# A change to a kernel

A Trainium2 kernel in Tile for eight cores. Each change is traced through the code before it is run; then its result is given, and at the end why.

## The inputs

From the reference program:

~~~python
kernel_name = 'mk_xattn_ffn_d1_seqx_r2_340537'
~~~

The reference program's inputs, by name, type and shape, before any split over the cores:

~~~text
x: bfloat16 [8, 512, 2048]
ctx_4096: bfloat16 [8, 512, 2048]
L0_ffn_W: bfloat16 [2048, 2048]
L0_ffn_bias: bfloat16 [2048]
L0_ffn_A: bfloat16 [16, 16, 2048]
L0_ffn_Bf: bfloat16 [16, 2048, 16]
L0_ffn_coeffs: bfloat16 [16]
L0_ffn_scales: bfloat16 [16]
~~~

## The kernel

This version passes the check below.

~~~python
import numpy as np
import concourse.bass as bass
import concourse.tile as tile
from concourse import mybir
from concourse.libnrt import (
    PhysicalAddress,
    get_dma_mask_from_physical,
    logical_to_physical_core_id,
)
BF = mybir.dt.bfloat16
FH = mybir.dt.float16
F32 = mybir.dt.float32
OP = mybir.AluOpType
ACT = mybir.ActivationFunctionType
ENG = mybir.EngineType
GROUPS = [list(range(8))]
P = 128
CORES = ("core_a", "core_b", "hbm")
def input_shard_spec():
    return {
        "x": (CORES, None, None),
        "ctx_4096": (CORES, None, None),
        "L0_ffn_W": (CORES, None),
        "L0_ffn_Bf": (None, CORES, None),
    }
def _bases():
    s = 1 / np.sqrt(512.0)
    ks = np.concatenate([[256], np.arange(1, 256)])[None, :]
    cyc, odd = 2 * np.pi * ks / 512, 2 * np.pi * (2 * np.arange(256)[None, :] + 1) / 1024
    j = np.arange(256)[:, None]
    h = np.where(j == 0, 0.5, 1.0)
    FC, FS, NC, NS = (s * f(w * (j - 255.5)) for w in (cyc, odd) for f in (np.cos, np.sin))
    KC, KS, KN, KM = (s * f(w * j) * h for w in (cyc, odd) for f in (np.cos, np.sin))
    FC[:, 0] = 0
    KS[:, 0] = 0
    KS[0, 0] = 0.5
    dc = np.zeros((256, 128))
    dc[:, 0] = h[:, 0] / 1024
    last = np.zeros((128, 128))
    last[0, 0] = 0.5
    wr = np.where(ks.T == 256, 1.0, 2.0)
    t = np.arange(256)[None, :] + 0.5
    IC, IS = wr * np.cos(cyc.T * t), -wr * np.sin(cyc.T * t)
    IC[0] = 0
    HC, HS = np.cos(odd.T * t), -np.sin(odd.T * t)
    fold = lambda m: m.reshape(2, 128, -1).transpose(1, 0, 2).reshape(128, -1)
    fwd = np.concatenate([fold(m) for m in (FC, FS, KC, KS, dc)] + [last] + [fold(m) for m in (KN, KM, NC, NS)], 1)
    GC = IC / 2
    GC[0] = 1
    inv = np.concatenate([fold(m) for m in (IC, IS, GC, IS / 2, HC, HS)], 1)
    eye = np.eye(128)
    eyes = np.concatenate([eye, eye, eye, -eye], 1)
    return (a.astype(np.float16) for a in (fwd, inv, eyes))
def kernel(tc, ins, outs):
    nc = tc.nc
    x, ctx = ins["x"], ins["ctx_4096"]
    W, A, Bf = ins["L0_ffn_W"], ins["L0_ffn_A"], ins["L0_ffn_Bf"]
    out = outs[0]
    fwd_np, inv_np, eyes_np = _bases()
    fwd_d = nc.inline_tensor(fwd_np, name="fwd_basis")
    inv_d = nc.inline_tensor(inv_np, name="inv_basis")
    eyes_d = nc.inline_tensor(eyes_np, name="eyes")
    NFW = fwd_np.shape[1]
    land = nc.dram_tensor("land", [3, 7, P * 1024], BF)
    turned = nc.dram_tensor("turned", [512, 2048], FH)
    from contextlib import ExitStack
    with ExitStack() as es:
        pool = lambda name, bufs=1, **k: es.enter_context(tc.sbuf_pool(name=name, bufs=bufs, **k))
        const = pool("const")
        keep = pool("keep")
        small = pool("small", 4)
        mids = ExitStack()
        mpool = lambda name, bufs: mids.enter_context(tc.sbuf_pool(name=name, bufs=bufs))
        mid, dbl, tri, quad = mpool("mid", 1), mpool("dbl", 2), mpool("tri", 3), mpool("quad", 4)
        ps = es.enter_context(tc.psum_pool(name="ps", bufs=2))
        xt = keep.tile([P, 4, 2048], BF, name="xt")
        x2 = xt[:].bitcast(FH)
        wall = keep.tile([P, 8, 16, 256], FH, name="wall")
        wmine = keep.tile([P, 16, 256], FH, name="wmine")
        fwd = const.tile([P, NFW], FH, name="fwd")
        inv = const.tile([P, 6, 2, 256], FH, name="inv")
        eyes = const.tile([P, 512], FH, name="eyes")
        vl = const.tile([P, 2048], BF, name="vl")
        eyeb = const.tile([P, P], BF, name="eyeb")
        bt = const.tile([P, 2, 256], FH, name="bt")
        eps = const.tile([P, 1], F32, name="eps")
        junk = const.tile([P, 1], F32, name="junk")
        avg = const.tile([P, P], FH, name="avg")
        xi = const.tile([P, 2], mybir.dt.int32, name="xi")
        ki = const.tile([P, 2, 4], mybir.dt.int32, name="ki")
        mv1 = const.tile([P, 4, 2], F32, name="mv1")
        rs1 = const.tile([P, 4], F32, name="rs1")
        wa = wall[:, 0:2].rearrange("p a j o -> p (a j o)").bitcast(BF).rearrange("p (i d) -> p i d", i=4)
        mrow = wall[:, 3, 0, :]
        jk = wall[:, 2, 0:8].rearrange("p j o -> p (j o)")
        tt, ts = nc.vector.tensor_tensor, nc.vector.tensor_scalar
        at = bass.IndirectOffsetOnAxis
        order, first_order = ExitStack(), ExitStack()
        order.enter_context(tc.manual_schedule(engines={ENG.PE, ENG.Activation, ENG.DVE}))
        first_order.enter_context(tc.manual_schedule(engines={ENG.Pool, ENG.SP}))
        nc.vector.memset(eps[:], 1e-5)
        nc.vector.memset(avg[:], -1 / 2048.0)
        nc.scalar.activation(junk[:], eps[:], ACT.Sqrt)
        nc.gpsimd.iota(xi[:], pattern=[[-P, 2]], base=511, channel_multiplier=-1)
        for j in range(2):
            nc.sync.dma_start(out=xt[:, j, :], in_=x[0, j * P : (j + 1) * P, :])
            last_x = nc.gpsimd.indirect_dma_start(out=xt[:, 2 + j, :], out_offset=None, in_=x[0], in_offset=at(ap=xi[:, j : j + 1], axis=0))
        nc.gpsimd.iota(ki[:], pattern=[[-P * 4, 2], [1, 4]], base=1020, channel_multiplier=-4)
        kts = []
        def load_ctx(c):
            kt = dbl.tile([P, 4, 512], BF, name="kt")
            first = nc.sync.dma_start(out=kt[:, 0:2, :], in_=ctx[0, 255:511, c * 512 : (c + 1) * 512].rearrange("(j p) f -> p j f", p=P))
            for j in range(2):
                nc.gpsimd.indirect_dma_start(
                    out=kt[:, 2 + j, :],
                    out_offset=None,
                    in_=ctx[0].rearrange("r (c f) -> (r c) f", c=4),
                    in_offset=at(ap=ki[:, j, c : c + 1], axis=0),
                )
            nc.sync.dma_start(out=vl[:, c * 512 : (c + 1) * 512], in_=ctx[0, 511, c * 512 : (c + 1) * 512].partition_broadcast(P))
            kts.append(kt)
            return first
        load_ctx(0)
        nc.gpsimd.dma_start(out=fwd[:, 0:2432], in_=fwd_d[:, 0:2432])
        nc.gpsimd.dma_start(out=inv[:, 0:2], in_=inv_d[:, 0:1024].rearrange("p (m t f) -> p m t f", m=2, t=2))
        tc.add_manual_dep(
            load_ctx(1).ins,
            last_x.ins.name,
            mybir.DependencyInfo(mybir.DependencyClass.Sync, mybir.DependencyReason.DATA),
            reason="x first",
        )
        nc.gpsimd.dma_start(out=fwd[:, 2432:NFW], in_=fwd_d[:, 2432:NFW])
        bfl = wall[:, 3, 2:4, :].bitcast(BF)
        cw = small.tile([P, 2, 2], BF, name="cw", bufs=1)
        wv = small.tile([P, 2], F32, name="wv", bufs=1)
        def load_weights():
            nc.sync.dma_start(out=eyes[:], in_=eyes_d[:, :])
            nc.sync.dma_start(out=wa[:, 0:2, :], in_=W[:, :].rearrange("(h p) d -> p h d", p=P))
            for h in range(2):
                nc.sync.dma_start(
                    out=bfl[:, h, :].rearrange("p (e r) -> p e r", e=16),
                    in_=Bf[:, h * P : (h + 1) * P, :].rearrange("e o r -> o e r"),
                )
                for i, nm in enumerate(("L0_ffn_coeffs", "L0_ffn_scales")):
                    src = ins[nm][h * 8 : (h + 1) * 8].unsqueeze(1).unsqueeze(2).to_broadcast([8, 16, 1])
                    nc.sync.dma_start(out=cw[:, h, i : i + 1], in_=src)
            nc.sync.dma_start(out=wa[:, 2:4, :], in_=A[:, :, :].rearrange("e r d -> (e r) d").rearrange("(h p) d -> p h d", p=P))
            nc.sync.dma_start(out=inv[:, 2:6], in_=inv_d[:, 1024:3072].rearrange("p (m t f) -> p m t f", m=4, t=2))
        FC, FS, KC, KS, KN, KM, NC, NS = range(8)
        fb = lambda m, t, f: fwd[:, m * 512 + (m >= 4) * 384 + t * 256 + f * P :][:, 0:P]
        IC, IS, GC, GS, HC, HS = range(6)
        vl2 = vl[:].bitcast(FH)
        def dft(dst, m, src, extra=(), tag="a"):
            for f in range(2):
                out = ps.tile([P, 512], F32, name="dftps", tag=tag, bufs=4 if tag == "a" else 2)
                mms = [(fb(m, t, f), src[:, t, :]) for t in range(2)] + (list(extra) if f == 0 else [])
                for i, (a, b) in enumerate(mms):
                    nc.tensor.matmul(out[:], lhsT=a, rhs=b, start=(i == 0), stop=(i == len(mms) - 1))
                nc.scalar.copy(dst[:, f, :], out[:])
        KF, K, QF, Q, S = ([None] * 4 for _ in range(5))
        def k_fold(c, eng, parts=range(3)):
            cs = slice(c * 512, (c + 1) * 512)
            kt = kts[c]
            if 0 in parts:
                KF[c] = dbl.tile([P, 2, 512], FH, name="ke"), kt[:, 0:2, :].bitcast(FH)
            ke, ko = KF[c]
            if 0 in parts:
                eng.tensor_tensor(out=ke[:], in0=kt[:, 0:2, :], in1=kt[:, 2:4, :], op=OP.add)
            if 1 in parts:
                eng.tensor_tensor(out=ko, in0=kt[:, 0:2, :], in1=kt[:, 2:4, :], op=OP.subtract)
                if c:
                    eng.tensor_copy(ko[0:1, 0, :], vl2[0:1, cs])
            if 2 in parts:
                eng.tensor_tensor(out=ke[:], in0=ke[:], in1=vl2[:, cs].unsqueeze(1).to_broadcast([P, 2, 512]), op=OP.subtract)
        def k_cyc(c, parts=(0, 1)):
            ke, ko = KF[c]
            if 0 in parts:
                K[c] = tri.tile([P, 4, 512], FH, name="kc"), tri.tile([P, 4, 512], FH, name="ks")
                dft(K[c][0][:, 0:2], KC, ke)
            if 1 in parts:
                const_part = [(fwd[:, 2048 + t * P : 2176 + t * P], ke[:, t, :]) for t in range(2)]
                if c == 0:
                    const_part.append((fwd[0:1, 2304:2432], vl2[0:1, 0:512]))
                dft(K[c][1][:, 0:2], KS, ko, const_part)
        def k_odd(c):
            (ke, ko), (kc, ks) = KF[c], K[c]
            dft(kc[:, 2:4], KN, ke)
            dft(ks[:, 2:4], KM, ko)
        def q_norm(c, later=False):
            cs = slice(c * 512, (c + 1) * 512)
            xn = dbl.tile([P, 4, 512], FH, name="xn")
            QF[c] = dbl.tile([P, 2, 512], FH, name="qe"), xn
            def tile(j):
                ts(out=xn[:, j, :], in0=xt[:, j, cs], scalar1=mv1[:, j, 0:1], scalar2=rs1[:, j : j + 1], op0=OP.subtract, op1=OP.mult)
            parts = [lambda j=j: tile(j) for j in range(4)]
            if later:
                return parts
            for f in parts:
                f()
        def q_pair(c):
            qe, xn = QF[c]
            tt(out=qe[:], in0=xn[:, 0:2, :], in1=xn[:, 2:4, :], op=OP.add)
            tt(out=xn[:, 0:2, :], in0=xn[:, 0:2, :], in1=xn[:, 2:4, :], op=OP.subtract)
        def q_dft(c):
            qe, qo = QF[c]
            Q[c] = qc, qs = mid.tile([P, 2, 512], FH, name="qc"), mid.tile([P, 2, 512], FH, name="qs")
            dft(qc[:], FC, qe)
            dft(qs[:], FS, qo[:, 0:2, :])
        def cross(c, meanwhile=()):
            (qc, qs), (kc, ks) = Q[c], K[c]
            S[c] = s = mid.tile([P, 2, 2, 512], FH, name="S")
            tt(out=s[:, 0], in0=qc[:], in1=kc[:, 0:2], op=OP.mult)
            for f in meanwhile[:2]:
                f()
            tt(out=s[:, 1], in0=qs[:], in1=kc[:, 0:2], op=OP.mult)
            for f in meanwhile[2:]:
                f()
            tt(out=qc[:], in0=qc[:], in1=ks[:, 0:2], op=OP.mult)
            tt(out=qs[:], in0=qs[:], in1=ks[:, 0:2], op=OP.mult)
            tt(out=s[:, 1], in0=qc[:], in1=s[:, 1], op=OP.subtract)
            tt(out=s[:, 0], in0=s[:, 0], in1=qs[:], op=OP.add)
        scs, eos = {}, {}
        def corr(c, ct):
            cp = ps.tile([P, 2, 256], F32, name="cp", tag="corr")
            for m in range(2):
                for f in range(2):
                    nc.tensor.matmul(cp[:, m, :], lhsT=S[c][:, m, f, ct * P : (ct + 1) * P], rhs=inv[:, IC + m, f, :], start=(f == 0), stop=(f == 1))
            eo = dbl.tile([P, 2, 256], F32, name="eo")
            nc.scalar.copy(eo[:], cp[:])
            eos[c, ct] = eo
        def corr_sum(c, ct, eng=nc.gpsimd):
            eo = eos[c, ct]
            sc = quad.tile([P, 2, 257], F32, name="sc")
            scs[c, ct] = sc
            flat = sc[:].rearrange("p a b -> p (a b)")
            pool_tt = eng.tensor_tensor
            pool_tt(out=flat[:, 1:256], in0=eo[:, 0, 0:255], in1=eo[:, 1, 0:255], op=OP.add)
            pool_tt(out=flat[:, 257:512], in0=eo[:, 0, 1:256], in1=eo[:, 1, 1:256], op=OP.subtract)
            pool_tt(out=flat[:, 512:513], in0=eo[:, 0, 255:256], in1=eo[:, 1, 255:256], op=OP.add)
            pool_tt(out=flat[:, 0:1], in0=eo[:, 0, 0:1], in1=eo[:, 1, 0:1], op=OP.subtract)
        wns = {}
        def top(c, cts):
            m8 = [small.tile([P, 2, 8], F32, name=nm) for nm in ("m8", "n8")]
            nm = small.tile([P, 2, 2], F32, name="nm")
            ws = []
            for i, ct in enumerate(cts):
                ex = quad.tile([P, 2, 256], FH, name="ex")
                rest = dbl.tile([P, 2, 256], F32, name="rest")
                wns[c, ct] = ex, nm[:, 1, i : i + 1]
                ws.append((i, scs[c, ct][:, :, 0:256], ex, rest))
            for i, cp, ex, rest in ws:
                nc.vector.max(out=m8[0][:, i, :], in_=cp)
            ts(out=nm[:, 0, :], in0=m8[0][:, :, 0], scalar1=-1.0, scalar2=None, op0=OP.mult)
            for i, cp, ex, rest in ws:
                nc.scalar.activation(ex[:], cp, ACT.Exp, bias=nm[:, 0, i : i + 1], scale=1.0)
            for i, cp, ex, rest in ws:
                nc.vector.match_replace(out=rest[:], in_to_replace=m8[0][:, i, :], in_values=cp, imm_value=-3.0e38)
            for i, cp, ex, rest in ws:
                nc.vector.max(out=m8[1][:, i, :], in_=rest[:])
            for i, cp, ex, rest in ws:
                nc.vector.scalar_tensor_tensor(out=ex[:], in0=cp, scalar=m8[1][:, i, 3:4], in1=ex[:], op0=OP.is_ge, op1=OP.mult, accum_out=nm[:, 1, i : i + 1])
            nc.vector.reciprocal(nm[:, 1, :], nm[:, 1, :])
        def top_scale(c, ct, eng=None):
            ex, nm = wns[c, ct]
            if eng:
                eng.tensor_scalar(out=ex[:], in0=ex[:], scalar1=nm, scalar2=None, op0=OP.mult)
            else:
                nc.scalar.mul(ex[:], ex[:], nm)
        WF = [None] * 4
        def w_fold(c, ct):
            if ct == 0:
                WF[c] = mid.tile([P, 4, 512], FH, name="wf")
            wn = wns[c, ct][0]
            wp = ps.tile([P, 4, P], F32, name="wp", tag="corr")
            for t in range(2):
                o2 = wp[:, 2 * t : 2 * t + 2, :]
                for h in range(2):
                    nc.tensor.matmul(o2, lhsT=wn[:, h, t * P : (t + 1) * P], rhs=eyes[:, h * 256 : (h + 1) * 256], start=(h == 0), stop=(h == 1))
            nc.scalar.copy(WF[c][:, :, ct * P : (ct + 1) * P], wp[:])
        WS = [None] * 4
        def w_dft(c, parts=range(4)):
            wfr = WF[c][:].rearrange("p (t e) c -> p e t c", e=2)
            if 0 in parts:
                new = (lambda nm: mid.tile([P, 4, 512], FH, name=nm)) if c != 2 else (lambda nm: dbl.tile([P, 4, 512], FH, name="xn"))
                WS[c] = new("wc"), new("ws")
            wc, ws = WS[c]
            other = "a" if c < 3 else "conv"
            for i in parts:
                cs = slice(i // 2 * 2, i // 2 * 2 + 2)
                dft((wc, ws)[i % 2][:, cs], (FC, FS, NC, NS)[i], wfr[:, i % 2], tag=other if i % 2 else "a")
        PR = [None] * 4
        def conv_mul(c):
            (kc, ks), (wc, ws) = K[c], WS[c]
            pr = mid.tile([P, 4, 512], FH, name="pr")[:] if c < 3 else mid.tile([P, 2, 2, 512], FH, name="S")[:].rearrange("p a b f -> p (a b) f")
            PR[c] = pr, kc
            for h in (slice(0, 4),) if c < 3 else (slice(0, 2), slice(2, 4)):
                tt(out=pr[:, h], in0=kc[:, h], in1=wc[:, h], op=OP.mult)
                tt(out=kc[:, h], in0=kc[:, h], in1=ws[:, h], op=OP.mult)
                tt(out=wc[:, h], in0=ks[:, h], in1=wc[:, h], op=OP.mult)
                tt(out=ws[:, h], in0=ks[:, h], in1=ws[:, h], op=OP.mult)
                tt(out=kc[:, h], in0=kc[:, h], in1=wc[:, h], op=OP.subtract)
                tt(out=pr[:, h], in0=pr[:, h], in1=ws[:, h], op=OP.add)
        def const_slot(c):
            nc.scalar.copy(PR[c][0][0:1, 0, :], K[c][1][0:1, 0, :])
        cvs, evs, uvs = {}, {}, {}
        def conv(c, i):
            t, o = divmod(i, 2)
            re, im = PR[c]
            cv = cvs[c, i] = ps.tile([P, 512], F32, name="cv", tag="conv")
            g, h = ((HS, im), (GC, re)) if o == 0 else ((HC, re), (GS, im))
            mms = [(inv[:, m, f, t * P : (t + 1) * P], src[:, f + (2 if m >= HC else 0), :]) for m, src in (g, h) for f in (1, 0)]
            for k, (a, b) in enumerate(mms):
                nc.tensor.matmul(cv[:], lhsT=a, rhs=b, start=(k == 0), stop=(k == len(mms) - 1))
        def conv_out(c, i, eng=None):
            t, o = divmod(i, 2)
            if o == 0:
                evs[c, t] = mid.tile([P, 2, 512], FH, name="ev")
            ev = evs[c, t]
            nc.scalar.copy(ev[:, o, :], cvs[c, i][:])
            if o == 1:
                eng = eng or nc.gpsimd
                uv = uvs[c, t] = mid.tile([P, 2, 512], FH, name="uv")
                eng.tensor_tensor(out=uv[:, 0, :], in0=ev[:, 0, :], in1=ev[:, 1, :], op=OP.add)
                eng.tensor_tensor(out=uv[:, 1, :], in0=ev[:, 0, :], in1=ev[:, 1, :], op=OP.subtract)
        def residual(c, t, eng):
            both = slice(t, t + 3, 2)
            cs = slice(c * 512, (c + 1) * 512)
            eng.tensor_tensor(out=x2[:, both, cs], in0=uvs[c, t][:], in1=xt[:, both, cs], op=OP.add)
        def w_small():
            for g in range(2):
                pt = ps.tile([P, 2, P], BF, name="pt", tag="conv")
                for h in range(2):
                    nc.tensor.transpose(pt[:, h, :], bfl[:, h, g * P : (g + 1) * P], eyeb[:])
                nc.scalar.mul(bt[:, g, :].rearrange("p (h q) -> p h q", h=2), pt[:], wv[:, g : g + 1])
        def w_eff(j):
            pw = ps.tile([P, 2, 256], F32, name="pw", tag="conv")
            for k in range(2):
                ds = slice((j + k) * P, (j + k + 1) * P)
                for g in range(2):
                    nc.tensor.matmul(pw[:, k, :], lhsT=wa[:, 2 + g, ds], rhs=bt[:, g, :], start=(g == 0), stop=False)
                for h in range(2):
                    nc.tensor.matmul(pw[:, k, h * P : (h + 1) * P], lhsT=wa[:, h, ds], rhs=eyes[:, 0:P], start=False, stop=(h == 1))
            nc.scalar.copy(wmine[:, j : j + 2, :], pw[:])
        def w_centre():
            pm = ps.tile([P, 256], F32, name="pm", tag="conv")
            for j in range(16):
                nc.tensor.matmul(pm[:], lhsT=avg[:], rhs=wmine[:, j, :], start=(j == 0), stop=(j == 15))
            return lambda: nc.scalar.copy(mrow, pm[:])
        def w_subtract(j, eng):
            eng.tensor_tensor(out=wmine[:, j : j + 4, :], in0=wmine[:, j : j + 4, :], in1=mrow.unsqueeze(1).to_broadcast([P, 4, 256]), op=OP.add)
        gathers = ExitStack()
        def w_gather():
            cc = gathers.enter_context(tc.collective(replica_groups=GROUPS, shared_outs=[wall[:]], sems=1))
            inc = cc.remote_dma_broadcast_einops(
                wall[:].rearrange("p r j o -> p r (j o)"),
                wmine[:].rearrange("p j o -> p (j o)"),
                remote_sem=cc.sems[0],
                repeat="R p f -> S p R f",
            )
            return lambda: cc.wait_inc(cc.sems[0], inc, acquire=[wall[:]])
        xT = lambda l: wmine[:, (l % 2) * 8 : (l % 2) * 8 + 8, :].rearrange("p a (b q) -> p (a b) q", b=2)
        def transp(l, j0, n):
            tp = ps.tile([P, n, P], FH, name="tp", tag="corr")
            for j in range(n):
                nc.tensor.transpose(tp[:, j, :], x2[:, l, (j0 + j) * P : (j0 + j + 1) * P], eyes[:, 0:P])
            nc.scalar.copy(xT(l)[:, j0 : j0 + n, :], tp[:])
        new_fp = lambda n=1024: [ps.tile([P, 512], F32, name="fp", tag="a", bufs=4) for _ in range(-(-n // 512))]
        def turn(c, t):
            rows = turned[384 - t * P : 512 - t * P, c * 512 : (c + 1) * 512]
            nc.sync.dma_start(out=rows, in_=x2[:, 2 + t, c * 512 : (c + 1) * 512])
            if c == 3:
                nc.gpsimd.indirect_dma_start(out=x2[:, 2 + t, :], out_offset=None, in_=turned[:, :], in_offset=at(ap=xi[:, t : t + 1], axis=0))
        def ffn(fp, l, o0, js, n=1024):
            w = min(n, 512)
            for o in range(0, n, 512):
                r = (o0 + o) // 256
                for j in js:
                    nc.tensor.matmul(
                        fp[o // 512][:, 0:w].rearrange("p (r o) -> p r o", o=256),
                        lhsT=xT(l)[:, j, :],
                        rhs=wall[:, r : r + w // 256, j, :],
                        start=(j == 0),
                        stop=(j == 15),
                    )
        def double_last(c, eng=None):
            cs = slice(c * 512, (c + 1) * 512)
            if eng:
                eng.tensor_scalar(out=vl2[:, cs], in0=vl[:, cs], scalar1=2.0, scalar2=None, op0=OP.mult)
            else:
                nc.scalar.mul(vl2[:, cs], vl[:, cs], 2.0)
        double_last(0)
        sm = small.tile([P, 2], F32, name="sm")
        nc.scalar.activation(jk, xt[:, 2, :], ACT.Square, accum_out=sm[:, 1:2])
        nc.scalar.activation(jk, xt[:, 2, :], ACT.Identity, accum_out=sm[:, 0:1])
        load_weights()
        for j in (0, 1, 3):
            st = small.tile([P, 4, 6], F32, name="st")
            for c in range(4):
                nc.vector.bn_stats(out=st[:, c, :], in_=xt[:, j, c * 512 : (c + 1) * 512])
            nc.vector.bn_aggr(out=mv1[:, j, :], in_=st[:])
        ts(out=sm[:], in0=sm[:], scalar1=1 / 2048.0, scalar2=None, op0=OP.mult)
        nc.vector.tensor_copy(mv1[:, 2, 0:1], sm[:, 0:1])
        tt(out=mv1[:, 2, 1:2], in0=sm[:, 0:1], in1=sm[:, 0:1], op=OP.mult)
        tt(out=mv1[:, 2, 1:2], in0=sm[:, 1:2], in1=mv1[:, 2, 1:2], op=OP.subtract)
        nc.scalar.activation(rs1[:], mv1[:, :, 1], ACT.Sqrt, bias=eps[:], scale=1.0)
        nc.scalar.activation(junk[:], eps[:], ACT.Exp)
        for part in (0, 2, 1):
            k_fold(0, nc.gpsimd, [part])
        nc.vector.reciprocal(rs1[:], rs1[:])
        q_norm(0)
        q_pair(0)
        warm = ps.tile([P, 512], F32, name="warm", tag="conv")
        for i in range(32):
            nc.tensor.matmul(warm[:], lhsT=avg[:], rhs=xt[:, i // 12, (i % 4) * 512 : (i % 4 + 1) * 512], start=True, stop=True)
        k_cyc(0, [0])
        q_dft(0)
        k_cyc(0, [1])
        double_last(1)
        k_fold(1, nc.gpsimd)
        cross(0, q_norm(1, True))
        q_pair(1)
        k_odd(0)
        corr(0, 0)
        corr_sum(0, 0, nc.vector)
        corr(0, 1)
        corr_sum(0, 1)
        load_ctx(2)
        nc.vector.tensor_copy(eyeb[:], eyes[:, 0:P])
        tt(out=wv[:], in0=cw[:, :, 0], in1=cw[:, :, 1], op=OP.mult)
        q_dft(1)
        top(0, (0, 1))
        k_cyc(1)
        corr(0, 2)
        corr_sum(0, 2)
        corr(0, 3)
        corr_sum(0, 3)
        def two(f, c, i, *a):
            f(c, i, *a)
            f(c, i + 1, *a)
        w_small()
        k_odd(1)
        double_last(2, nc.vector)
        k_fold(2, nc.gpsimd)
        for j in range(0, 10, 2):
            w_eff(j)
        two(top_scale, 0, 0, nc.vector)
        for j in range(10, 16, 2):
            w_eff(j)
        cross(1)
        two(corr, 1, 0)
        two(corr_sum, 1, 0)
        load_ctx(3)
        q_norm(2)
        q_pair(2)
        top(0, (2, 3))
        two(w_fold, 0, 0)
        q_dft(2)
        two(corr, 1, 2)
        two(corr_sum, 1, 2)
        mean_out = w_centre()
        top(1, (0, 1))
        double_last(3)
        two(top_scale, 0, 2)
        mean_out()
        for j in range(0, 16, 4):
            w_subtract(j, nc.vector if j == 12 else nc.gpsimd)
        gathered = w_gather()
        k_fold(3, nc.gpsimd)
        k_cyc(2)
        two(w_fold, 0, 2)
        w_dft(0)
        two(top_scale, 1, 0)
        two(w_fold, 1, 0)
        cross(2)
        two(corr, 2, 0)
        two(corr_sum, 2, 0)
        q_norm(3)
        q_pair(3)
        k_odd(2)
        conv_mul(0)
        const_slot(0)
        two(conv, 0, 0)
        two(conv_out, 0, 0)
        top(1, (2, 3))
        q_dft(3)
        two(corr, 2, 2)
        two(corr_sum, 2, 2)
        residual(0, 0, nc.gpsimd)
        turn(0, 0)
        two(conv, 0, 2)
        top(2, (0, 1))
        two(top_scale, 1, 2)
        k_cyc(3)
        two(w_fold, 1, 2)
        two(conv_out, 0, 2)
        residual(0, 1, nc.gpsimd)
        turn(0, 1)
        two(top_scale, 2, 0)
        w_dft(1, [0, 1])
        cross(3)
        top(2, (2, 3))
        w_dft(1, [2, 3])
        gathered()
        gathers.close()
        fps = [new_fp()]
        transp(0, 0, 4)
        two(w_fold, 2, 0)
        two(corr, 3, 0)
        two(corr_sum, 3, 0)
        two(top_scale, 2, 2)
        ffn(fps[0], 0, 0, range(4))
        two(corr, 3, 2)
        two(corr_sum, 3, 2)
        two(w_fold, 2, 2)
        conv_mul(1)
        w_dft(2, [0, 1])
        top(3, (0, 1))
        w_dft(2, [2, 3])
        const_slot(1)
        two(conv, 1, 0)
        two(conv_out, 1, 0)
        residual(1, 0, nc.gpsimd)
        turn(1, 0)
        top(3, (2, 3))
        k_odd(3)
        two(top_scale, 3, 0, nc.vector)
        two(top_scale, 3, 2, nc.vector)
        two(conv, 1, 2)
        two(conv_out, 1, 2)
        residual(1, 1, nc.gpsimd)
        turn(1, 1)
        conv_mul(2)
        two(w_fold, 3, 0)
        two(w_fold, 3, 2)
        w_dft(3)
        transp(0, 4, 4)
        const_slot(2)
        two(conv, 2, 0)
        two(conv_out, 2, 0)
        nc.scalar.activation(junk[:], wns[3, 3][1], ACT.Sqrt)
        ffn(fps[0], 0, 0, range(4, 8))
        residual(2, 0, nc.gpsimd)
        turn(2, 0)
        conv_mul(3)
        two(conv, 2, 2)
        first_order.close()
        bias = vl
        nc.sync.dma_start(out=bias[:], in_=ins["L0_ffn_bias"][:].partition_broadcast(P))
        stats = {}
        def rstd2(l, cs):
            if l not in stats:
                stats[l] = small.tile([P, 4, 6], F32, name="st2"), small.tile([P, 4], F32, name="mv2")
            st, mv = stats[l]
            for c in cs:
                nc.vector.bn_stats(out=st[:, c, :], in_=x2[:, l, c * 512 : (c + 1) * 512])
            if 3 in cs:
                nc.vector.bn_aggr(out=mv[:, 0:2], in_=st[:])
                nc.scalar.activation(mv[:, 3:4], mv[:, 1:2], ACT.Sqrt, bias=eps[:], scale=1.0)
                nc.vector.reciprocal(mv[:, 3:4], mv[:, 3:4])
        def add_bias(l, c0, n):
            cs = slice(c0 * 512, (c0 + n) * 512)
            tt(out=x2[:, l, cs], in0=x2[:, l, cs], in1=bias[:, cs], op=OP.add)
        pieces = [(l, o0, 1024) for l in range(2) for o0 in (0, 1024)] + [(2, 0, 512), (2, 512, 512), (2, 1024, 512), (2, 1536, 512), (3, 0, 512), (3, 512, 512), (3, 1024, 512), (3, 1536, 256), (3, 1792, 256)]
        def finish(ob, k, fp):
            l, o0, n = pieces[k]
            for o in range(0, n, 512):
                w = min(n, 512)
                nc.vector.scalar_tensor_tensor(
                    out=ob[:, o : o + w],
                    in0=fp[o // 512][:, 0:w],
                    scalar=stats[l][1][:, 3:4],
                    in1=x2[:, l, o0 + o : o0 + o + w],
                    op0=OP.mult,
                    op1=OP.add,
                )
        rstd2(0, range(2))
        rstd2(1, range(2))
        conv_out(2, 2)
        conv_out(2, 3, nc.vector)
        residual(2, 1, nc.vector)
        turn(2, 1)
        fps.append(new_fp())
        ffn(fps[1], 0, 1024, range(4))
        const_slot(3)
        two(conv, 3, 0)
        transp(0, 8, 4)
        ffn(fps[1], 0, 1024, range(4, 8))
        ffn(fps[0], 0, 0, range(8, 12))
        ffn(fps[1], 0, 1024, range(8, 12))
        conv_out(3, 0)
        conv_out(3, 1, nc.vector)
        residual(3, 0, nc.vector)
        turn(3, 0)
        rstd2(0, range(2, 4))
        two(conv, 3, 2)
        transp(0, 12, 4)
        add_bias(0, 0, 4)
        conv_out(3, 2)
        conv_out(3, 3, nc.vector)
        residual(3, 1, nc.vector)
        turn(3, 1)
        ffn(fps[0], 0, 0, range(12, 16))
        ob0 = fwd[:, 0:1024].bitcast(BF)
        finish(ob0, 0, fps[0])
        transp(1, 0, 8)
        rstd2(1, [2])
        mids.close()
        fin = pool("fin", 1, reuse_waits="tile")
        lands = []
        for k, (l, o0, n) in enumerate(pieces):
            if k < 3:
                lands.append(land[k].rearrange("r (p o) -> p r o", p=P))
            else:
                lands.append(fin.tile([P, 7, n], BF, name=f"land{k}")[:])
        def finish_cols(cc, k, fp):
            l, o0, n = pieces[k]
            os_ = slice(o0, o0 + n)
            if k == 0:
                ob = ob0
            else:
                ob = fin.tile([P, 1024], BF, name="ob", bufs=4)[:]
                finish(ob, k, fp)
            row = (0, 128, 384, 256)[l]
            ls = slice(row, row + P)
            ld = lands[k]
            for arm in tc.SwitchCoreId([ENG.Pool, ENG.SP], n=128):
                r = arm.logical % 8
                base = arm.logical - r
                phys = lambda q: logical_to_physical_core_id(base + q, arm.node_id_4, trn_type="TRN2")
                if r == 0:
                    if k == 0:
                        cc.wait_entry_barrier(synchronizes=[land[:]] + lands[3:])
                    tot = sum(bin(get_dma_mask_from_physical(phys(q), arm.pa.phys)).count("1") for q in range(1, 8))
                    nc.sync.dma_start(out=out[0, ls, os_], in_=ob[:, 0:n])
                    cc.wait_inc(cc.sems[k], tot, acquire=[ld])
                    nc.sync.dma_start(out=out[1:8, ls, os_].rearrange("r p o -> p r o"), in_=ld)
                else:
                    dp = PhysicalAddress.from_phys(phys(0), node_id=arm.node_id_4)
                    cc.remote_dma(
                        ld[:, r - 1, :],
                        ob[:, 0:n],
                        remote_sem=cc.sems[k],
                        pid=dp.pnc,
                        routing_id=dp.rid,
                        dma_engine_mask=get_dma_mask_from_physical(arm.pa.phys, dp.phys),
                    )
        with tc.collective(replica_groups=GROUPS, shared_outs=[land[:]] + lands[3:], sems=len(pieces)) as cc:
            for k, (l, o0, n) in enumerate(pieces):
                if k == 2:
                    rstd2(1, [3])
                    add_bias(1, 0, 4)
                if l == 0:
                    fp = fps[k]
                    if k == 1:
                        ffn(fp, l, o0, range(12, 16))
                        transp(1, 8, 8)
                else:
                    fp = new_fp(n)
                    ffn(fp, l, o0, range(16), n)
                if o0 == 0 and l in (1, 2):
                    transp(l + 1, 0, 8)
                    transp(l + 1, 8, 8)
                finish_cols(cc, k, fp)
                if o0 == 0 and l in (1, 2):
                    rstd2(l + 1, range(4))
                    add_bias(l + 1, 0, 4)
        order.close()
~~~

## The check

Each version is built for the chip and then run in the instruction-level simulator with its race detector on. The run must end, and the outputs must be finite and agree with the reference within bounds. A version can fail by a data race, a semaphore race, a deadlock, NaN or inf, wrong values, a read of memory that it has not written, or a refusal by the build. The simulator fills memory that was never written with NaN and refuses most reads of bytes that still belong to an earlier tile. Tile gives a tile its slot at its first write; tiles of one tag take their slots in the order in which the code first writes them, while other ready work may be reordered; a deadlock over slots is found when the kernel is built. The race detector takes semaphore waits and drains, with what follows from them, as order. Queue order serves between TensorE's matmuls and transposes, except in the row-tile case below; on another engine it does not order a compute instruction's write after an earlier compute instruction's read, whatever the distance. It also counts as data races, when nothing orders them, two engines on one PSUM bank and 32-partition quadrant, reads included; two matmuls from different row tiles of one tiling mode into one bank and quadrant; and two Pool instructions in which different Q7 cores both read or both write the same 16 partitions, the cores being counted from each operand's start partition. A wait on an engine's compute instruction covers its earlier compute instructions. Most reads of SBUF or PSUM bytes last written under another tensor's name are refused, padding included.

## Change 1, to the kernel above

~~~diff
--- before.py
+++ after.py
@@ -271,7 +271,7 @@
             if ct == 0:
                 WF[c] = mid.tile([P, 4, 512], FH, name="wf")
             wn = wns[c, ct][0]
-            wp = ps.tile([P, 4, P], F32, name="wp", tag="corr")
+            wp = ps.tile([P, 4, P], F32, name="wp", tag="corr" if (c, ct) < (2, 2) else "a", bufs=2 if (c, ct) < (2, 2) else 4)
             for t in range(2):
                 o2 = wp[:, 2 * t : 2 * t + 2, :]
                 for h in range(2):
@@ -360,11 +360,11 @@
             return lambda: cc.wait_inc(cc.sems[0], inc, acquire=[wall[:]])
         xT = lambda l: wmine[:, (l % 2) * 8 : (l % 2) * 8 + 8, :].rearrange("p a (b q) -> p (a b) q", b=2)
         def transp(l, j0, n):
-            tp = ps.tile([P, n, P], FH, name="tp", tag="corr")
+            tp = ps.tile([P, n, P], FH, name="tp", tag="conv" if l else "a" if j0 else "corr", bufs=4 if not l and j0 else 2)
             for j in range(n):
                 nc.tensor.transpose(tp[:, j, :], x2[:, l, (j0 + j) * P : (j0 + j + 1) * P], eyes[:, 0:P])
             nc.scalar.copy(xT(l)[:, j0 : j0 + n, :], tp[:])
-        new_fp = lambda n=1024: [ps.tile([P, 512], F32, name="fp", tag="a", bufs=4) for _ in range(-(-n // 512))]
+        new_fp = lambda n=1024, tag="a": [ps.tile([P, 512], F32, name="fp", tag=tag, bufs=4 if tag == "a" else 2) for _ in range(-(-n // 512))]
         def turn(c, t):
             rows = turned[384 - t * P : 512 - t * P, c * 512 : (c + 1) * 512]
             nc.sync.dma_start(out=rows, in_=x2[:, 2 + t, c * 512 : (c + 1) * 512])
@@ -509,20 +509,23 @@
         two(corr_sum, 3, 0)
         two(top_scale, 2, 2)
         ffn(fps[0], 0, 0, range(4))
+        k_odd(3)
         two(corr, 3, 2)
         two(corr_sum, 3, 2)
         two(w_fold, 2, 2)
         conv_mul(1)
-        w_dft(2, [0, 1])
+        const_slot(1)
+        fps.append(new_fp(tag="corr"))
+        ffn(fps[1], 0, 1024, range(4))
         top(3, (0, 1))
-        w_dft(2, [2, 3])
-        const_slot(1)
+        w_dft(2, [0])
         two(conv, 1, 0)
         two(conv_out, 1, 0)
         residual(1, 0, nc.gpsimd)
         turn(1, 0)
+        w_dft(2, [1])
         top(3, (2, 3))
-        k_odd(3)
+        w_dft(2, [2, 3])
         two(top_scale, 3, 0, nc.vector)
         two(top_scale, 3, 2, nc.vector)
         two(conv, 1, 2)
@@ -579,8 +582,6 @@
         conv_out(2, 3, nc.vector)
         residual(2, 1, nc.vector)
         turn(2, 1)
-        fps.append(new_fp())
-        ffn(fps[1], 0, 1024, range(4))
         const_slot(3)
         two(conv, 3, 0)
         transp(0, 8, 4)
~~~

### Trace

**Step 1. Hunks in order.**
- `w_fold`: `wp` for (2,2), (2,3) and all of c=3 moves from PSUM tag "corr" (2 bufs) to "a" (4 bufs).
- `transp`: l=0, j0=0 stays on "corr"; l=0, j0>0 goes to "a"; l≥1 goes to "conv".
- `new_fp` gains a tag argument.
- `k_odd(3)` moves ahead of `corr(3,2)`; `const_slot(1)` moves up; `fps[1]` is made early on "corr" with its j=0..3 matmuls; `w_dft(2)` is split into [0], [1], [2,3] around `conv(1,0)` and `top(3,(2,3))`.
- The later creation of `fps[1]` and its `range(4)` trip go.

**Step 2. Bank sizes and counts.** `wp` is 4·128·4 = 2048 B. `tp` is 1024 B at n=4 and 2048 B at n=8. Every tag is still one bank per slot: 4+2+2 = 8. The bufs expressions give 4 for "a" and 2 otherwise: `bufs=4 if not l and j0 else 2` matches its tag in all three cases. `(2,0)<(2,2)` and `(2,1)<(2,2)` are true, so those two stay on "corr".

**Step 3. Does "corr" lock up under `fps[1]`?** `new_fp(tag="corr")` takes both slots until `finish` at k=1. Earlier users are `transp(0,0,4)`, `w_fold(2,0/1)` and `corr(3,0..3)`. The last two `cp` tiles are freed by `nc.scalar.copy(eo[:], cp[:])`. That copy needs an `eo` slot from `corr_sum(3,0)` and `(3,1)` on Pool. Their `sc` slots come from (2,0) and (2,1), read by `top(2,(0,1))`; `sc` for (3,2), (3,3) needs `top(2,(2,3))`. All of these are earlier on DVE. After `fps[1]`, `w_fold(3,*)` is on "a", `transp(0,4/8/12,4)` on "a", and `transp(1..3)` on "conv". No later tile asks for "corr".

**Step 4. Does "a" have room?** `fps[0]` holds two slots from `ffn(fps[0], 0, 0, range(4))`. Two rotate through `k_odd(3)`'s four tiles, `w_fold(2,2/3)`, `w_dft(2)`, `w_fold(3,*)`, the even parts of `w_dft(3)` and the l=0 transposes. Each is emptied by one ACT copy in the same order as the PE writes. `finish(ob0, 0, fps[0])` frees the held pair before k=2 calls `new_fp(1024)`.

**Step 5. Does "conv" have room for `transp(1,0,8)`?** The preceding tiles are `conv(3,2)` and `(3,3)`. They are read by `conv_out(3,2)` and `(3,3)`, both ahead of it on ACT. In the loop no other "conv" tile is open, so each transpose needs only the copy two before it.

**Step 6. Do PE, ACT and DVE wait in a ring?** ACT now runs `top_scale(2,2/3)`, `k_odd(3)` copies, `eo` copies, `wp` copies, `const_slot(1)`, exps of `top(3,(0,1))`, then `w_dft(2,[0])`. `const_slot(1)` waits for `conv_mul(1)`, which needs the `w_dft(1)` copies and the old `pr` read by `conv(0,3)`; both precede. `conv_mul(1)` is ahead of `top(3,(0,1))` on DVE, and the exps' `ex` slots come from (2,0) and (2,1), freed by `w_fold(2,0/1)`. PE's `conv(1,0)` needs `const_slot(1)`, which is earlier. For `top(3,(2,3))`, `ex` needs `w_fold(2,2/3)`, also earlier. No ring forms.

**Step 7. Is moved data ready?** `k_odd(3)` reads `KF[3]` from `k_fold(3, nc.gpsimd)` and writes `kc[:, 2:4]`, `ks[:, 2:4]` of tiles created in `k_cyc(3)`; `cross(3)` uses only `0:2`. The early `ffn` reads `xT(0)[:, 0:4]`, filled by `transp(0, 0, 4)`, and `wall` ranks 4..7 after `gathered()`. The next trip, `range(4, 8)`, follows `transp(0, 4, 4)`.

**Step 8. Accumulation.** Could another `start` clear `fps[1]`'s bits between trips? The Trainium skill's PSUM page says a first matmul clears bits over its own 2 KiB bank and quadrants. Each fp tile owns a bank, and its start is only at `j == 0`. In `wp`, the t=0 group has ended before t=1 starts.

**Step 9. Split `w_dft(2)`.** Part 0 makes `WS[2]` in the "xn" slots; the old `xn` 2 and 3 were last read in `q_dft(2)` and `q_dft(3)`. Part 1 first writes `ws` later, still second in order. `WF[2]` is complete after `w_fold(2,3)` and is replaced by `w_fold(3,0)`, after `w_dft(2, [2, 3])`. `conv_mul(2)` follows all four parts.

**Step 10. Forecast.** No fault was found. The riskiest access is `fps[1]` holding both "corr" banks for so long; the retagged `wp` and `tp` lines close it. A pass is expected.

Verdict before the run: it passes the check (chance of passing: 90 in 100).

### Result

The version passed the check.

## Why change 1 passed

A near version deadlocked:

~~~text
concourse.bass_interp.DeadlockException: Deadlock detected!
Tile tp_1483 (needed by I-1484, InstMatmult from kernel.py::365) is waiting for a slot of tag 'conv' of pool 'ps' (bufs=2); all of that tag's slots are held by cv_1473, cv_1478.
If the tiles on a line above must be live at the same time, raise bufs= for their tag or give some of them another tag.
Core 0, ins I-1485, InstMatmult from kernel.py::365 deadlocked waiting for instruction I-1484, InstMatmult from kernel.py::365 to start in instruction I-1485
Core 0, ins I-1486, InstMatmult from kernel.py::365 deadlocked waiting for instruction I-1485, InstMatmult from kernel.py::365 to start in instruction I-1486
[cut]
~~~

From that version to this one:

~~~diff
--- before.py
+++ after.py
@@ -361,5 +361,5 @@
         xT = lambda l: wmine[:, (l % 2) * 8 : (l % 2) * 8 + 8, :].rearrange("p a (b q) -> p (a b) q", b=2)
         def transp(l, j0, n):
-            tp = ps.tile([P, n, P], FH, name="tp", tag="conv")
+            tp = ps.tile([P, n, P], FH, name="tp", tag="conv" if l else "a" if j0 else "corr", bufs=4 if not l and j0 else 2)
             for j in range(n):
                 nc.tensor.transpose(tp[:, j, :], x2[:, l, (j0 + j) * P : (j0 + j + 1) * P], eyes[:, 0:P])
~~~

The tightest place is `transp(0, 8, 4)`. In the manual orders of the PE and ACT it stands after `two(conv, 3, 0)` and before `conv_out(3, 0)` and `conv_out(3, 1, nc.vector)`. Those two calls empty both `cv` tiles, which fill both "conv" slots.

The line that keeps it right is `tag="conv" if l else "a" if j0 else "corr"`. Of "a"'s four slots `fps[0]` holds two, and the ACT copies of `w_dft(3)` and `transp(0, 4, 4)`, earlier in ACT order, empty the other two. `transp(0, 12, 4)`, between `two(conv, 3, 2)` and `conv_out(3, 2)`, is in the same position.

The near version differs only in `tag="conv"` for every `tp`. Its message says `tp_1483` waits for a "conv" slot held by `cv_1473` and `cv_1478`, likely those of `conv(3, 0)` and `conv(3, 1)`. The copy of `tp` stands ahead of `conv_out` on ACT, so the slots can never come free. That rule, that a tile needs a slot and manual order fixes who frees it, comes from the message and the code.

In the kernel before the change `tp` used "corr". "corr" is now held by `fps[1]` until `finish` at k=1, so "corr" would not do for j0>0 either. For l≥1 the `cv` tiles are already emptied, so "conv" is free.

On a chip. No chip run of this version is shown, and a pass in the simulator leaves that open.

The trace in hindsight. The forecast was right. Step 4 decided it: two "a" slots held by `fps[0]`, two that rotate, each emptied by an ACT copy in PE order. Step 3 closed the long hold on "corr". Step 5 tested the "conv" order for `transp(1,0,8)` and the transposes of the loop; no step set `transp(0, 8, 4)` and `transp(0, 12, 4)` against the two open `cv` tiles, which is the hazard of the near version.

Step 4 is false in "the l=0 transposes" as users of "a": three of the four are; `transp(0, 0, 4)` takes "corr". The other numbers recount correctly: 4+2+2 = 8 banks, four tiles in `k_odd(3)`, ranks 4 to 7. The pass settles the ring question of step 6 for this build. No step rested on left-out lines.

To carry over. When a tile gets another PSUM tag under a manual schedule, list the tiles of that tag still open at each of its call sites, and check that the instruction emptying one stands before the new tile's own copy on its engine.
